# A change to a kernel

A Trainium2 kernel in raw Bass. Each change is traced through the code before it is run; then its result is given, and at the end why.

## The inputs

The reference program's inputs, by name, type and shape:

~~~text
x: float32 [4, 512, 512]
ctx_512: float32 [4, 512, 128]
L0_xattn_W0: float32 [8, 128, 64]
L0_xattn_a_self0: float32 [8, 64]
L0_xattn_a_neigh0: float32 [8, 64]
L0_xattn_b0: float32 [8, 64]
L0_xattn_W1: float32 [8, 512, 64]
L0_xattn_a_self1: float32 [8, 64]
L0_xattn_a_neigh1: float32 [8, 64]
L0_xattn_b1: float32 [8, 64]
L0_ffn_gate_w: float32 [64, 512]
L0_ffn_gate_up_proj: float32 [64, 512, 384]
L0_ffn_down_proj: float32 [64, 192, 512]
L0_ffn_shared_gate_w: float32 [384, 512]
L0_ffn_shared_up_w: float32 [384, 512]
L0_ffn_shared_down_w: float32 [512, 384]
~~~

## The kernel

This version passes the check below. Parts that the changes do not touch are left out, as marked.

~~~python
from contextlib import ExitStack
import concourse.bass as bass
import concourse.mybir as mybir
F32 = mybir.dt.float32
U32 = mybir.dt.uint32
I32 = mybir.dt.int32
ALU = mybir.AluOpType
ACT = mybir.ActivationFunctionType
AX_X = mybir.AxisListType.X
RMAX = bass.bass_isa.ReduceOp.max
P = 128
B, N, D = 4, 512, 512
FIN, H, O = 128, 8, 64
T = B * N
NT = T // P
TB = N // P
KC = D // P
E, TOPK, CAP = 64, 6, 128
I = 192
IH = I // 2
SI = 2 * I
SC = SI // P
ROW = D + E
# ... lines 24 to 28 left out
HALF = T // 2
# ... lines 30 to 38 left out
def allocate(nc, ctx, k):
    def sb(name, shape, dt=F32):
        return ctx.enter_context(nc.sbuf_tensor(name, shape, dt))
    k.x = sb("x", [P, NT, D])
    k.ident = sb("ident", [P, P])
    k.ones = sb("ones", [P, P])
    k.flag = sb("flag", [1, 1], I32)
# ... lines 46 to 51 stand in the diff
        def sb(name, shape, dt=F32):
            return ctx.enter_context(nc.sbuf_tensor(name, shape, dt))
        def sem(name):
            return ctx.enter_context(nc.semaphore(name))
        w0 = sb("w0", [P, H * O])
        w1 = sb("w1", [P, KC, H * O])
        absw = sb("absw", [P, KC + 1, H * O])
        b0t = sb("b0t", [P, KC])
        b1bc = sb("b1bc", [P, H * O])
        nodes = sb("nodes", [P, NT, FIN])
        small = sb("small", [H, 5, O])
        bounds = sb("bounds", [H, 8])
        bounds_max = sb("bounds_max", [H, 4])
# ... lines 65 to 68 left out
        top = sb("top", [P, NT, 8])
        top_ix = sb("top_ix", [P, NT, 8], U32)
        node = sb("node", [P, NT], U32)
        node2 = sb("node2", [P, NT], U32)
        bn = sb("bn", [P, NT, 6])
        mv = sb("mv", [P, NT, 2])
        rstd = sb("rstd", [P, NT])
        gap = sb("gap", [P, NT])
        lead = sb("lead", [P, NT])
        mhalf = sb("mhalf", [P, NT])
# ... lines 79 to 90 stand in the diff
        x_in = [sem(f"x_in{b}") for b in range(B)]
        nodes_in = [sem(f"nodes_in{b}") for b in range(B)]
        w_in, small_in, w1_in = sem("w_in"), sem("small_in"), sem("w1_in")
        consts = sem("consts")
        vch = sem("vch")
        node_ready, node2_in = sem("node_ready"), sem("node2_in")
        node_stored = [sem(f"node_stored{j}") for j in range(2)]
# ... lines 98 to 105 stand in the diff
        raw_in, wT_done, wT_sb = sem("raw_in"), sem("wT_done"), sem("wT_sb")
        bank = k.psum
        GT, L1, L2 = bank[0], bank[1:3], bank[3:5]
        CS = bank[5:7]
        WT = bank[1:3]
        wt = []
        for c in range(KC):
            wt.append(([gate_raw[:, :].rearrange("e (p c) -> e c p", c=KC)[:, c, :]], E, k.gateT[:, c, :]))
        for c in range(KC):
            for g in range(2):
                wt.append(([raw[:, g * SC + s, :].rearrange("q (p c) -> q c p", c=KC)[:, c, :] for s in range(SC)],
                           P, k.upT[:, c, g * SI:(g + 1) * SI]))
        for s in range(SC):
            wt.append(([raw_down[:, c, s * P:(s + 1) * P] for c in range(KC)], P, k.downT[:, s, :]))
        with nc.Block() as block:
            @block.sync
            def _(sp):
                def load_nodes(b):
                    sp.dma_start(nodes[:, b * TB:(b + 1) * TB, :],
                                 a["ctx"][b * N:(b + 1) * N, :].rearrange("(t p) f -> p t f", p=P)).then_inc(nodes_in[b], 16)
# ... lines 126 to 135 left out
                for c in range(KC):
                    sp.dma_start(w1[:, c, :].rearrange("f (h o) -> f h o", h=H),
                                 a["W1"][:, c * P:(c + 1) * P, :].rearrange("h f o -> f h o")).then_inc(w1_in, 16)
                sp.dma_start(b1bc[:], a["b1"].rearrange("h o -> (h o)").rearrange("(u d) -> u d", u=1)
                             .broadcast_to([P, H * O])).then_inc(w1_in, 16)
# ... lines 141 to 148 left out
                sp.dma_start(raw[:, 0:SC, :], a["sh_gate"].rearrange("(s p) d -> p s d", p=P)).then_inc(raw_in, 16)
                sp.dma_start(raw[:, SC:2 * SC, :], a["sh_up"].rearrange("(s p) d -> p s d", p=P)).then_inc(raw_in, 16)
                sp.dma_start(raw_down[:], a["sh_down"].rearrange("(c p) s -> p c s", p=P)).then_inc(raw_in, 16)
                for b in range(B):
                    sp.wait_ge(z2_ready, (b + 1) * TB)
                    sp.dma_start(a[f"feat_dram{b}"].rearrange("(t p) d -> p t d", p=P),
                                 feat[:, b % 2]).then_inc(feat_out[b % 2], 16)
            @block.gpsimd
            def _(pool):
                nc.gpsimd.memset(k.ident[:], 0.0).then_inc(pch, 1)
                pool.wait_ge(pch, 1)
                nc.gpsimd.affine_select(out=k.ident[:], in_=k.ident[:], compare_op=ALU.not_equal, fill=1.0,
# ... lines 161 to 166 stand in the diff
                                   node[:, b * TB:(b + 1) * TB], allow_slow_non_contiguous=True).then_inc(node_stored[b % 2], 16)
                def node_of_node(b):
                    pool.wait_ge(node_stored[b % 2], 16 * (b // 2 + 1))
# ... lines 170 to 173 left out
                store_node(0)
                for b in range(B):
                    if b + 1 < B:
                        store_node(b + 1)
                    node_of_node(b)
                pool.wait_ge(var_ready, 1)
                nc.gpsimd.tensor_tensor(rstd[:], rstd[:], mhalf[:], ALU.pow).then_inc(rstd_ready, 1)
                pool.wait_ge(node2_in, 16 * NT)
                for b in range(B):
                    pool.wait_ge(feat_out[b % 2], 16 * (b // 2 + 1))
                    if b:
                        pool.wait_ge(x2_ready, b * TB)
# ... lines 186 to 189 left out
                    for t in range(TB):
                        n = b * TB + t
                        pool.wait_ge(picked_in[t], 16 * (b + 1))
                        nc.gpsimd.tensor_tensor(k.x[:, n, :], k.x[:, n, :], picked[:, t, :], ALU.add).then_inc(x2_ready, 1)
                    if b == 2:
                        pool.wait_ge(bounds_ready, 1)
                        nc.gpsimd.partition_all_reduce(bounds_max[:, 0:3], bounds[:, 0:3], H, RMAX).then_inc(reduced, 1)
# ... lines 197 to 199 left out
            def _(pe):
                def first_layer(b):
# ... lines 202 to 204 left out
                    for t in range(TB):
                        last = nc.tensor.transpose(GT[:, t * P:(t + 1) * P], nodes[:, b * TB + t, :], k.ident[:])
                    last.then_inc(gT_done, 1)
                    pe.wait_ge(gT_sb, b + 1)
# ... lines 209 to 215 stand in the diff
                    for t in range(TB):
                        n = b * TB + t
                        if n >= 2:
                            pe.wait_ge(s2_ready, n - 1)
                        for c in range(KC):
                            if t == 0:
                                pe.wait_ge(h1_ready, b * KC + c + 1)
                            last = nc.tensor.matmul(L2[t % 2][:], h1T[:, b % 2, c, t * P:(t + 1) * P], w1[:, c, :],
                                                    start=(c == 0), stop=(c == KC - 1))
                        last.then_inc(l2_done, 1)
                pe.wait_ge(consts, 1)
# ... lines 227 to 229 left out
                for b in range(B):
                    if b + 1 < B:
# ... lines 232 to 240 left out
                for j, (parts, r, dst) in enumerate(wt):
                    if j >= 2:
                        pe.wait_ge(wT_sb, j - 1)
                    for q, src in enumerate(parts):
                        last = nc.tensor.transpose(WT[j % 2][:, q * r:(q + 1) * r], src, k.ident[0:r, 0:r])
                    last.then_inc(wT_done, 1)
            @block.scalar
            def _(act):
                def first_layer(b):
                    act.wait_ge(gT_done, b + 1)
                    if b >= 2:
                        act.wait_ge(l1_done, (b - 1) * KC)
                    nc.scalar.activation(ctxT[:, b % 2, :], GT[:], ACT.Copy).then_inc(gT_sb, 1)
                    for c in range(KC):
# ... lines 255 to 262 stand in the diff
                for b in range(B):
                    if b + 1 < B:
                        first_layer(b + 1)
                    for t in range(TB):
# ... lines 267 to 274 stand in the diff
                            act.wait_ge(w1_in, 16 * (KC + 1))
                            nc.scalar.activation(absw[:, t, :], w1[:, t, :], ACT.Abs).then_inc(absw_done, 1)
# ... lines 277 to 282 left out
                    if b == 2:
                        act.wait_ge(gT_done, B)
# ... lines 285 to 289 left out
            def _(dve):
                chain = [0]
                def link(ins):
                    chain[0] += 1
                    ins.then_inc(vch, 1)
                    dve.wait_ge(vch, chain[0])
                def first_layer(b):
# ... lines 297 to 319 stand in the diff
                        last = nc.vector.max(top[:, t, :], k.x[:, t, :])
                    link(last)
                    for t in range(b * TB, (b + 1) * TB):
                        last = nc.vector.max_index(top_ix[:, t, :], top[:, t, :], k.x[:, t, :])
                    link(last)
                    nc.vector.tensor_copy(node[:, b * TB:(b + 1) * TB], top_ix[:, b * TB:(b + 1) * TB, 0]).then_inc(node_ready, 1)
                def second_layer(b, moments):
                    for t in range(TB):
                        n = b * TB + t
                        for j in moments[t]:
# ... lines 330 to 336 stand in the diff
                first_layer(0)
                largest(0)
# ... lines 339 to 345 left out
                dve.wait_ge(bn_ready, NT)
                for t in range(NT):
                    last = nc.vector.bn_aggr(mv[:, t, :], bn[:, t, :])
                link(last)
                nc.vector.tensor_scalar(rstd[:], mv[:, :, 1], EPS, None, ALU.add).then_inc(var_ready, 1)
# ... lines 351 to 353 left out
                nc.vector.tensor_tensor(bounds[:, 0:1], bounds[:, 3:4], bounds[:, 4:5], ALU.add)
                nc.vector.tensor_tensor(bounds[:, 1:2], bounds[:, 5:6], bounds[:, 6:7], ALU.add)
# ... lines 356 to 361 left out
                dve.wait_ge(rstd_ready, 1)
# ... lines 363 to 386 left out
def general_block(nc, k, a):
    with ExitStack() as ctx:
        def sb(name, shape, dt=F32):
            return ctx.enter_context(nc.sbuf_tensor(name, shape, dt))
# ... lines 391 to 397 left out
        rstd = sb("g_rstd", [P, TB])
        mhalf = sb("g_mhalf", [P, TB])
        mask = sb("g_mask", [P, TB, N])
        inT = sb("g_inT", [P, KC, N])
        feat = sb("g_feat", [P, TB, H * O])
# ... lines 403 to 413 left out
        bank = k.psum
# ... lines 415 to 428 left out
        def load_weights(sp):
            sp.dma_start(w0[:, 0, :].rearrange("f (h o) -> f h o", h=H), a["W0"].rearrange("h f o -> f h o")).then_inc(loaded, 16)
# ... lines 431 to 433 left out
            for j, name in enumerate(("a_self0", "a_neigh0", "b0", "a_self1", "a_neigh1", "b1")):
                sp.dma_start(avec[:, j, :], a[name].rearrange("h o -> (h o)").rearrange("(u d) -> u d", u=1)
                             .broadcast_to([P, H * O])).then_inc(loaded, 16)
# ... lines 437 to 485 left out
        with nc.Fori(0, B) as b:
            def load(sp):
                sp.dma_start(xg[:], a["x"][bass.ds(b, 1)].rearrange("u (t p) d -> p (u t) d", p=P)).then_inc(nodes_in, 16)
                sp.dma_start(cg[:], a["ctx"][bass.ds(b * N, N), :].rearrange("(t p) f -> p t f", p=P)).then_inc(nodes_in, 16)
# ... lines 490 to 492 left out
            stage(vector=each(lambda t: nc.vector.bn_stats(bn[:, t, :], xg[:, t, :])),
                  tensor=each(lambda t: nc.tensor.transpose(bank[0][:, t * P:(t + 1) * P], cg[:, t, :], k.ident[:])))
            stage(vector=each(lambda t: nc.vector.bn_aggr(mv[:, t, :], bn[:, t, :])),
                  scalar=lambda: nc.scalar.activation(inT[:, 0, :], bank[0][:], ACT.Copy))
            stage(vector=lambda: nc.vector.tensor_scalar(rstd[:], mv[:, :, 1], EPS, None, ALU.add))
            stage(gpsimd=lambda: nc.gpsimd.tensor_tensor(rstd[:], rstd[:], mhalf[:], ALU.pow))
            stage(vector=each(lambda t: nc.vector.tensor_scalar(work[:, t, :], xg[:, t, :], mv[:, t, 0:1], rstd[:, t:t + 1],
                                                                ALU.subtract, ALU.mult)))
            stage(vector=lambda: nc.vector.tensor_scalar(flat(mask[:]), flat(work[:]), -1.0, 1.0, ALU.mult, ALU.add))
            stage(vector=lambda: nc.vector.tensor_scalar(flat(mask[:]), flat(mask[:]), MASK_VAL, None, ALU.mult))
            layer(1, w0, 0)
            stage(tensor=each(lambda q: nc.tensor.transpose(bank[q // TB][:, (q % TB) * P:(q % TB + 1) * P],
                                                            o[:, q % TB, (q // TB) * P:(q // TB + 1) * P], k.ident[:]), KC * TB))
            stage(scalar=each(lambda c: nc.scalar.activation(inT[:, c, :], bank[c][:], ACT.Copy), KC))
            layer(KC, w1, 3)
            stage(vector=lambda: nc.vector.tensor_tensor(k.x[:, bass.ds(b * TB, TB), :], xg[:], o[:], ALU.add))
def experts_block(nc, k, a):
    with ExitStack() as ctx:
        def sb(name, shape, dt=F32):
            return ctx.enter_context(nc.sbuf_tensor(name, shape, dt))
        def sem(name):
            return ctx.enter_context(nc.semaphore(name))
        bank = k.psum
        gateT, upT, downT = k.gateT, k.upT, k.downT
        bn = sb("bn_c", [P, 2, TB, 6])
        mv = sb("mv_c", [P, 2, TB, 2])
        rstd = sb("rstd_c", [P, 2, TB])
        mhalf = sb("mhalf_c", [P, TB])
        rows = sb("rows", [P, 2, TB, ROW])
        xnT = sb("xnT", [P, KC, T])
        top = sb("top_c", [P, TB, 8])
        nmax = sb("nmax", [P, TB])
        lg = sb("lg", [P, TB, E])
        ex = sb("ex", [P, TB, E])
        esum = sb("esum", [P, TB])
        rsum = sb("rsum", [P, TB])
        key = sb("key", [P, TB, E])
        ktop = sb("ktop", [P, TB, 8])
# ... lines 531 to 549 stand in the diff
        gxT = sb("gxT", [P, 2, KC, P])
        slot_w = sb("slot_w", [P, 2, 1])
# ... lines 552 to 554 left out
        y = sb("y", [P, 2, D])
        idx_g = sb("idx_g", [P, U, 1], U32)
# ... lines 557 to 563 stand in the diff
        logits, nmax_ready, exp_done, rows_full, left_ready, leftT_done, val_ready = (
            sem(s) for s in ("logits", "nmax_ready", "exp_done", "rows_full", "left_ready", "leftT_done", "val_ready"))
        cand_ready, both_in, slots_ready, slotsT_done, table_ready = (
            sem(s) for s in ("cand_ready", "both_in", "slots_ready", "slotsT_done", "table_ready"))
        sup_done, sg_ready, shid_ready, sdn_done, x3_ready, x3_out = (
            sem(s) for s in ("sup_done", "sg_ready", "shid_ready", "sdn_done", "x3_ready", "x3_out"))
        w_in = [sem(f"ew_in{u}") for u in range(U)]
        g_in = [sem(f"eg_in{u}") for u in range(U)]
# ... lines 572 to 578 stand in the diff
                    w = a[name]
                    return w[e] if isinstance(e, int) else w[bass.ds(e, 1)].rearrange("u r n -> (u r) n")
# ... lines 581 to 583 left out
            def _(sp):
                for u in range(U):
                    load_expert(sp, u, u)
                for b in range(B):
                    sp.wait_ge(rows_full, b + 1)
                    sp.dma_start(a["rows_dram"][b * N:(b + 1) * N, :].rearrange("(t p) r -> p t r", p=P),
                                 rows[:, b % 2]).then_inc(rows_out[b % 2], 16)
                sp.wait_ge(cand_ready, 1)
                sp.dma_start(both[:, 0:CAP], cand[0:E, :]).then_inc(both_in, 16)
                sp.dma_start(both[:, CAP:2 * CAP], cand[E:2 * E, :]).then_inc(both_in, 16)
                for b in range(B):
                    sp.wait_ge(x3_ready, (b + 1) * TB)
                    sp.dma_start(a["out"][b * N:(b + 1) * N, :].rearrange("(t p) d -> p t d", p=P),
                                 k.x[:, b * TB:(b + 1) * TB, :]).then_inc(x3_out, 16)
                with sp.Fori(1, E // U) as i:
                    for u in range(U):
                        sp.wait_ge(dn_done, (i - 1) * U + u + 1)
                        load_expert(sp, i * U + u, u)
# ... lines 602 to 615 stand in the diff
                def scatter(e, u):
                    if not (isinstance(e, int) and e == 0):
                        if due(e * 16):
                            pool.wait_ge(scat, e * 16)
                        pool.sem_inc(pool_passed, 1)
                    nc.gpsimd.tensor_copy(idx_s[:, u % 2, :], table[:, bass.ds(e, 1)]).then_inc(y_free, 1)
# ... lines 622 to 624 left out
                    pool.indirect_dma_start(a["out"][:, :], bass.IndirectOffsetOnAxis(ap=idx_s[:, u % 2, :], axis=0),
                                            y[:, u % 2, :], None, compute_op=ALU.add).then_inc(scat, 16)
                pool.wait_ge(table_ready, 1)
                for j in range(2):
                    pool.wait_ge(rows_out[j], 16 * B // 2)
                for e in range(U - 1):
                    nc.gpsimd.tensor_copy(idx_g[:, e, :], table[:, e:e + 1]).then_inc(pidx, 1)
# ... lines 632 to 634 left out
                def gather_ahead(n, i, u):
# ... lines 636 to 642 left out
                    nc.gpsimd.tensor_copy(idx_g[:, s, :], table[:, bass.ds(e, 1)]).then_inc(pidx, 1)
# ... lines 644 to 653 left out
                pool.wait_ge(x3_out, 16 * B)
                for i in turns(pool, E // U - 1):
                    turn(i, False)
                turn(E // U - 1, True)
                pool.wait_ge(scat, 16 * E)
            @block.tensor
            def _(pe):
                def gate(b):
                    for t in range(TB):
                        n = b * TB + t
                        pe.wait_ge(xn_ready, n + 1)
                        if n >= 2:
                            pe.wait_ge(xT_sb, n - 1)
                        for c in range(KC):
# ... lines 668 to 689 stand in the diff
                    for t in range(TB):
                        n = b * TB + t
                        if n >= 2:
                            pe.wait_ge(x3_ready, n - 1)
# ... lines 694 to 723 stand in the diff
                    for c in range(KC):
                        last = nc.tensor.transpose(GT[u % 2][:, c * P:(c + 1) * P], gx[:, u % U, c * P:(c + 1) * P], k.ident[:])
# ... lines 726 to 750 left out
                pe.wait_ge(table_ready, 1)
                pe.wait_ge(x3_ready, NT)
# ... lines 753 to 755 left out
                with pe.Fori(1, E // U - 1) as i:
                    for u in range(U):
                        step(i, u, False, False)
                for u in range(U):
                    step(E // U - 1, u, False, u == U - 1)
                down(E - 1, U - 1)
            @block.scalar
            def _(act):
                def transposed(b):
                    for t in range(TB):
                        n = b * TB + t
                        act.wait_ge(xT_done, n + 1)
                        nc.scalar.activation(xnT[:, :, n * P:(n + 1) * P], XT[t % 2][:].rearrange("p (c q) -> p c q", c=KC),
                                             ACT.Copy).then_inc(xT_sb, 1)
                def gate_exp(b):
                    act.wait_ge(nmax_ready, b + 1)
                    if b:
                        act.wait_ge(rows_full, b)
                    for t in range(TB):
# ... lines 775 to 798 stand in the diff
                                         ACT.Copy).then_inc(gxT_ready, 1)
                def step(i, u, last_step):
# ... lines 801 to 804 left out
                    nc.scalar.activation(eg[:], bank[4 + u % 2][:, 0:I], ACT.Silu).then_inc(eg_ready, 1)
# ... lines 806 to 808 left out
                for i in turns(act, E // U - 1):
                    for u in range(U):
                        step(i, u, False)
                for u in range(U):
# ... lines 813 to 819 stand in the diff
                    ins.then_inc(vch, 1)
                    dve.wait_ge(vch, chain[0])
                def moments(b):
                    for t in range(TB):
                        last = nc.vector.bn_stats(bn[:, b % 2, t, :], k.x[:, b * TB + t, :])
                    link(last)
                    for t in range(TB):
                        last = nc.vector.bn_aggr(mv[:, b % 2, t, :], bn[:, b % 2, t, :])
                    link(last)
                    nc.vector.tensor_scalar(rstd[:, b % 2], mv[:, b % 2, :, 1], EPS, None, ALU.add).then_inc(var_ready, 1)
                def norm(b):
                    dve.wait_ge(rstd_ready, b + 1)
                    if b >= 2:
                        dve.wait_ge(rows_out[b % 2], 16)
                        dve.wait_ge(xT_done, (b - 1) * TB)
                    for t in range(TB):
                        nc.vector.tensor_scalar(
                            rows[:, b % 2, t, 0:D].rearrange("q (c p) -> q c p", c=KC),
                            k.x[:, b * TB + t, :].rearrange("q (p c) -> q c p", c=KC),
                            mv[:, b % 2, t, 0:1], rstd[:, b % 2, t:t + 1], ALU.subtract, ALU.mult).then_inc(xn_ready, 1)
                def route(b):
# ... lines 841 to 847 stand in the diff
                    link(last)
                    nc.vector.tensor_scalar(nmax[:], top[:, :, 0], -1.0, None, ALU.mult).then_inc(nmax_ready, 1)
                    for t in range(TB):
                        last = nc.vector.tensor_scalar(key[:, t, :], lg[:, t, :], top[:, t, 0:1], EXP_FLOOR,
                                                       ALU.subtract, ALU.max)
                    link(last)
                    for t in range(TB):
                        last = nc.vector.max(ktop[:, t, :], key[:, t, :])
                    link(last)
                    for t in range(TB):
                        nc.vector.match_replace(krep[:, t, :], ktop[:, t, :], key[:, t, :], -1000.0)
                        last = nc.vector.max_index(kix[:, t, :], ktop[:, t, :], key[:, t, :])
                    link(last)
                    nc.vector.tensor_copy(kixf[:], kix[:])
                    link(nc.vector.tensor_scalar(krep[:], krep[:], -500.0, None, ALU.is_gt))
                    for j in (TOPK, TOPK + 1):
                        for t in range(TB):
                            last = nc.vector.scalar_tensor_tensor(krep[:, t, :], iota_e[:], kixf[:, t, j:j + 1],
                                                                  krep[:, t, :], ALU.is_equal, ALU.add)
                        link(last)
                    nc.vector.tensor_copy(left[:, b * TB * E:(b + 1) * TB * E],
                                          krep[:].rearrange("p t e -> p (t e)")).then_inc(left_ready, 1)
                    dve.wait_ge(exp_done, b + 1)
                    nc.vector.reciprocal(rsum[:], esum[:])
                    link(nc.vector.scalar_tensor_tensor(ex[:], krep[:], 0.0, ex[:], ALU.is_equal, ALU.mult))
                    for t in range(TB):
                        last = nc.vector.tensor_scalar(rows[:, b % 2, t, D:ROW], ex[:, t, :], rsum[:, t:t + 1], None, ALU.mult)
# ... lines 875 to 885 stand in the diff
                    nc.vector.tensor_tensor(k.x[:, n, :], SD[t % 2][:], k.x[:, n, :], ALU.add).then_inc(x3_ready, 1)
                def extract(r):
                    link(nc.vector.max(cand[:, r * 8:(r + 1) * 8], val[:]))
                    last = nc.vector.match_replace(val[:], cand[:, r * 8:(r + 1) * 8], val[:], 0.0)
                    if r == R - 1:
                        last.then_inc(cand_ready, 1)
                    else:
                        link(last)
                def merge(r):
                    link(nc.vector.max(slots[:, r * 8:(r + 1) * 8], both[:]))
                    if r < R - 1:
                        link(nc.vector.match_replace(both[:], slots[:, r * 8:(r + 1) * 8], both[:], 0.0))
                R = CAP // 8
                moments(0)
                moments(1)
                norm(0)
                norm(1)
                route(0)
# ... lines 904 to 954 stand in the diff
                    nc.vector.tensor_scalar(y[:, u % 2, :], bank[6][:], slot_w[:, u % 2, :], None, ALU.mult).then_inc(y_ready, 1)
                def step(i, u, first):
# ... lines 957 to 965 left out
                    nc.vector.tensor_tensor(hid[:].rearrange("s j p -> s p j"), bank[4 + u % 2][:, I:2 * I].rearrange("s (p j) -> s p j", j=2),
                                            eg[:].rearrange("s (p j) -> s p j", j=2), ALU.mult).then_inc(hid_ready, 1)
# ... lines 968 to 970 left out
                    nc.vector.tensor_copy(hidT[:, u % 2, :, :].rearrange("p j q -> p (j q)"), bank[3][0:IH, 0:2 * P]).then_inc(hidT_ready, 1)
                for u in range(U):
                    step(0, u, u == 0)
                with dve.Fori(1, E // U) as i:
# ... lines 975 to 1012 left out
~~~

## The check

Each version is built for the chip and then run in the instruction-level simulator with its race detector on. The run must end, and the outputs must be finite and agree with the reference within bounds. A version can fail by a data race, a semaphore race, a deadlock, NaN or inf, wrong values, a read of memory that it has not written, or a refusal by the build. The simulator fills memory that was never written with NaN and refuses most reads of bytes that still belong to an earlier tile.

## Change 1, to the kernel above

~~~diff
--- before.py
+++ after.py
@@ -46,6 +46,8 @@
     k.gateT = sb("gateT", [P, KC, E])
     k.upT = sb("upT", [P, KC, 2 * SI])
     k.downT = sb("downT", [P, SC, D])
+    k.iota_e = sb("iota_e", [P, E])
+    k.order = sb("order", [P, HALF])
     k.psum = [ctx.enter_context(nc.psum_tensor(f"bank{i}", [P, 512], F32)) for i in range(8)]
 def attention_block(nc, k, a):
     with ExitStack() as ctx:
@@ -79,12 +81,14 @@
         ctxT = sb("ctxT", [P, 2, N])
         h1T = sb("h1T", [P, 2, KC, N])
         ex1 = sb("ex1", [P, 2, N])
-        em1 = sb("em1", [P, 2, N])
+        re1 = sb("re1", [P, 2, N])
         s2 = sb("s2", [P, 2, H * O])
         ex2 = sb("ex2", [P, 2, H * O])
-        em2 = sb("em2", [P, 2, H * O])
+        re2 = sb("re2", [P, 2, H * O])
         feat = sb("feat", [P, 2, TB, H * O])
         picked = sb("picked", [P, TB, H * O])
+        iota_ei = sb("iota_ei", [P, E], I32)
+        order_i = sb("order_i", [P, HALF], I32)
         gate_raw = sb("gate_raw", [E, D])
         raw = sb("raw", [P, 2 * SC, D])
         raw_down = sb("raw_down", [P, KC, SI])
@@ -98,8 +102,8 @@
         feat_out = [sem(f"feat_out{j}") for j in range(2)]
         picked_in = [sem(f"picked_in{t}") for t in range(TB)]
         gT_done, gT_sb = sem("gT_done"), sem("gT_sb")
-        l1_done, l1_exp, l1_em, h1_ready = (sem(s) for s in ("l1_done", "l1_exp", "l1_em", "h1_ready"))
-        l2_done, s2_ready, l2_exp, em2_ready, z2_ready, x2_ready = (sem(s) for s in ("l2_done", "s2_ready", "l2_exp", "em2_ready", "z2_ready", "x2_ready"))
+        l1_done, l1_exp, h1_ready = (sem(s) for s in ("l1_done", "l1_exp", "h1_ready"))
+        l2_done, s2_ready, l2_exp, z2_ready, x2_ready = (sem(s) for s in ("l2_done", "s2_ready", "l2_exp", "z2_ready", "x2_ready"))
         absw_done, colsum_done, abs_small, bounds_ready, reduced, rstd_ready, var_ready, rows_ready = (
             sem(s) for s in ("absw_done", "colsum_done", "abs_small", "bounds_ready", "reduced", "rstd_ready", "var_ready", "rows_ready"))
         pch, bn_ready = sem("pch"), sem("bn_ready")
@@ -161,6 +165,14 @@
                                         base=0, pattern=[[-1, P]], channel_multiplier=1)
                 nc.gpsimd.memset(k.ones[:], 1.0)
                 nc.gpsimd.memset(mhalf[:], -0.5).then_inc(consts, 1)
+                nc.gpsimd.iota(iota_ei[:], pattern=[[1, E]], base=0, channel_multiplier=0).then_inc(pch, 1)
+                for u in range(2):
+                    pool.wait_ge(pch, u + 2)
+                    nc.gpsimd.iota(order_i[u * E:(u + 1) * E, :], pattern=[[-2 * P, NT // 2], [-1, P]],
+                                   base=3 * T - u * P, channel_multiplier=0).then_inc(pch, 1)
+                pool.wait_ge(pch, 4)
+                nc.gpsimd.tensor_copy(k.iota_e[:], iota_ei[:])
+                nc.gpsimd.tensor_copy(k.order[:], order_i[:])
                 def store_node(b):
                     pool.wait_ge(node_ready, b + 1)
                     pool.dma_start(a[f"node_dram{b}"].rearrange("(t p) u -> p (t u)", p=P),
@@ -209,7 +221,7 @@
                     for c in range(KC):
                         m = b * KC + c
                         if m >= 2:
-                            pe.wait_ge(h1_ready, m - 1)
+                            pe.wait_ge(l1_exp, m - 1)
                         nc.tensor.matmul(L1[c % 2][:], w0[:, c * P:(c + 1) * P], ctxT[:, b % 2, :],
                                          start=True, stop=True).then_inc(l1_done, 1)
                 def second_layer(b):
@@ -255,8 +267,9 @@
                         m = b * KC + c
                         act.wait_ge(l1_done, m + 1)
                         if m >= 2:
-                            act.wait_ge(l1_em, m - 1)
-                        nc.scalar.activation(ex1[:, c % 2, :], L1[c % 2][:], ACT.Exp,
+                            act.wait_ge(h1_ready, m - 1)
+                        nc.scalar.activation(ex1[:, c % 2, :], L1[c % 2][:], ACT.Exp, bias=b0t[:, c:c + 1])
+                        nc.scalar.activation(re1[:, c % 2, :], L1[c % 2][:], ACT.Relu,
                                              bias=b0t[:, c:c + 1]).then_inc(l1_exp, 1)
                 act.wait_ge(w_in, 32)
                 first_layer(0)
@@ -267,8 +280,9 @@
                         n = b * TB + t
                         act.wait_ge(s2_ready, n + 1)
                         if n >= 2:
-                            act.wait_ge(em2_ready, n - 1)
-                        nc.scalar.activation(ex2[:, t % 2, :], s2[:, t % 2, :], ACT.Exp).then_inc(l2_exp, 1)
+                            act.wait_ge(z2_ready, n - 1)
+                        nc.scalar.activation(ex2[:, t % 2, :], s2[:, t % 2, :], ACT.Exp)
+                        nc.scalar.activation(re2[:, t % 2, :], s2[:, t % 2, :], ACT.Relu).then_inc(l2_exp, 1)
                         if b == 0 and t == 0:
                             nc.scalar.activation(absw[:, KC, :], w0[:], ACT.Abs).then_inc(absw_done, 1)
                         if b == 0:
@@ -297,23 +311,17 @@
                     for c in range(KC):
                         m = b * KC + c
                         dve.wait_ge(l1_exp, m + 1)
-                        if m >= 2:
-                            dve.wait_ge(h1_ready, m - 1)
-                        nc.vector.tensor_scalar(em1[:, c % 2, :], ex1[:, c % 2, :], 1.0, -1.0,
-                                                ALU.min, ALU.add).then_inc(l1_em, 1)
-                        dve.wait_ge(l1_em, m + 1)
                         if b >= 2 and c == 0:
                             dve.wait_ge(l2_done, (b - 1) * TB)
-                        nc.vector.scalar_tensor_tensor(h1T[:, b % 2, c, :], L1[c % 2][:], b0t[:, c:c + 1],
-                                                       em1[:, c % 2, :], ALU.add, ALU.max).then_inc(h1_ready, 1)
+                        nc.vector.scalar_tensor_tensor(h1T[:, b % 2, c, :], ex1[:, c % 2, :], -1.0,
+                                                       re1[:, c % 2, :], ALU.add, ALU.min).then_inc(h1_ready, 1)
                 def elu2(n):
                     b, t, s = n // TB, n % TB, n % 2
                     dve.wait_ge(l2_exp, n + 1)
-                    nc.vector.tensor_scalar(em2[:, s, :], ex2[:, s, :], 1.0, -1.0, ALU.min, ALU.add).then_inc(em2_ready, 1)
-                    dve.wait_ge(em2_ready, n + 1)
                     if b >= 2 and t == 0:
                         dve.wait_ge(feat_out[b % 2], 16)
-                    nc.vector.tensor_tensor(feat[:, b % 2, t, :], s2[:, s, :], em2[:, s, :], ALU.max).then_inc(z2_ready, 1)
+                    nc.vector.scalar_tensor_tensor(feat[:, b % 2, t, :], ex2[:, s, :], -1.0, re2[:, s, :],
+                                                   ALU.add, ALU.min).then_inc(z2_ready, 1)
                 def largest(b):
                     dve.wait_ge(x_in[b], 16)
                     for t in range(b * TB, (b + 1) * TB):
@@ -330,7 +338,7 @@
                             nc.vector.bn_stats(bn[:, j, :], k.x[:, j, :]).then_inc(bn_ready, 1)
                         dve.wait_ge(l2_done, n + 1)
                         if n >= 2:
-                            dve.wait_ge(z2_ready, n - 1)
+                            dve.wait_ge(l2_exp, n - 1)
                         nc.vector.tensor_tensor(s2[:, t % 2, :], L2[t % 2][:], b1bc[:], ALU.add).then_inc(s2_ready, 1)
                         if n:
                             elu2(n - 1)
@@ -531,19 +539,16 @@
         kix = sb("kix", [P, TB, 8], U32)
         kixf = sb("kixf", [P, TB, 8])
         krep = sb("krep", [P, TB, E])
-        iota_e = sb("iota_e", [P, E])
-        iota_ei = sb("iota_ei", [P, E], I32)
+        iota_e, order = k.iota_e, k.order
         left = sb("left", [P, NT * E])
-        order_i = sb("order_i", [P, HALF], I32)
-        order = sb("order", [P, HALF])
         val = sb("val", [P, HALF])
         cand = sb("cand", [P, CAP])
         both = sb("both", [E, 2 * CAP])
         slots = sb("slots", [E, CAP])
         late = sb("late", [E, CAP])
         table = sb("table", [P, E], U32)
-        sg = sb("sg", [P, N])
-        shid = sb("shid", [P, SC, N])
+        sg = sb("sg", [P, 2, N])
+        shid = sb("shid", [P, 2, SC, N])
         gu_w = sb("gu_w", [P, U, KC, 2 * I])
         dn_w = sb("dn_w", [IH, U, 2, D])
         gx = sb("gx", [P, U, ROW])
@@ -557,7 +562,7 @@
         idx_s = sb("idx_s", [P, 2, 1], U32)
         lg_ready = sem("lg_ready")
         rows_out = [sem(f"rows_out{j}") for j in range(2)]
-        cc, vch = sem("cc"), sem("vch_c")
+        vch = sem("vch_c")
         pool_passed = sem("pool_passed")
         var_ready, rstd_ready, xn_ready, xT_done, xT_sb = (
             sem(s) for s in ("var_ready_c", "rstd_ready_c", "xn_ready", "xT_done", "xT_sb"))
@@ -572,7 +577,8 @@
         pidx, gT_done, gxT_ready, w_copied, gu_done, eg_ready, hid_ready, hT_done, hidT_ready, dn_done, y_ready, y_free, scat = (
             sem(s) for s in ("pidx", "egT_done", "gxT_ready", "w_copied", "gu_done", "eg_ready", "hid_ready",
                              "hT_done", "hidT_ready", "dn_done", "y_ready", "y_free", "scat"))
-        XT, LG, UP, SD = bank[0:2], bank[2:4], bank[4:6], bank[6:8]
+        XT, LG, UP, SD = bank[0:2], bank[2], bank[3:7], bank[0:2]
+        LEFT = (bank[2], bank[7])
         with nc.Block() as block:
             def load_expert(sp, e, u):
                 def of(name):
@@ -602,14 +608,6 @@
             @block.gpsimd
             def _(pool):
                 nc.gpsimd.memset(mhalf[:], -0.5)
-                nc.gpsimd.iota(iota_ei[:], pattern=[[1, E]], base=0, channel_multiplier=0).then_inc(cc, 1)
-                for u in range(2):
-                    pool.wait_ge(cc, u + 1)
-                    nc.gpsimd.iota(order_i[u * E:(u + 1) * E, :], pattern=[[-2 * P, NT // 2], [-1, P]],
-                                   base=3 * T - u * P, channel_multiplier=0).then_inc(cc, 1)
-                pool.wait_ge(cc, 3)
-                nc.gpsimd.tensor_copy(iota_e[:], iota_ei[:])
-                nc.gpsimd.tensor_copy(order[:], order_i[:]).then_inc(cc, 1)
                 for b in range(B):
                     pool.wait_ge(var_ready, b + 1)
                     nc.gpsimd.tensor_tensor(rstd[:, b % 2], rstd[:, b % 2], mhalf[:], ALU.pow).then_inc(rstd_ready, 1)
@@ -668,22 +666,23 @@
                             last = nc.tensor.transpose(XT[t % 2][:, c * P:(c + 1) * P], rows[:, b % 2, t, c * P:(c + 1) * P],
                                                        k.ident[:])
                         last.then_inc(xT_done, 1)
-                    if b >= 2:
-                        pe.wait_ge(lg_ready, b - 1)
+                    if b:
+                        pe.wait_ge(lg_ready, b)
                     for t in range(TB):
                         n = b * TB + t
                         pe.wait_ge(xT_sb, n + 1)
                         for c in range(KC):
-                            last = nc.tensor.matmul(LG[b % 2][:, t * E:(t + 1) * E], xnT[:, c, n * P:(n + 1) * P],
+                            last = nc.tensor.matmul(LG[:, t * E:(t + 1) * E], xnT[:, c, n * P:(n + 1) * P],
                                                     gateT[:, c, :], start=(c == 0), stop=(c == KC - 1))
                     last.then_inc(logits, 1)
                 def shared_up(b, s):
-                    if b + s:
-                        pe.wait_ge(sg_ready, b * SC + s)
-                        pe.wait_ge(shid_ready, b * SC + s)
+                    m = b * SC + s
+                    if m >= 2:
+                        pe.wait_ge(sg_ready, m - 1)
+                        pe.wait_ge(shid_ready, m - 1)
                     for g in range(2):
                         for c in range(KC):
-                            last = nc.tensor.matmul(UP[g][:], upT[:, c, g * SI + s * P:g * SI + (s + 1) * P],
+                            last = nc.tensor.matmul(UP[2 * (m % 2) + g][:], upT[:, c, g * SI + s * P:g * SI + (s + 1) * P],
                                                     xnT[:, c, b * N:(b + 1) * N], start=(c == 0), stop=(c == KC - 1))
                         last.then_inc(sup_done, 1)
                 def shared_down(b):
@@ -694,30 +693,37 @@
                         for s in range(SC):
                             if t == 0:
                                 pe.wait_ge(shid_ready, b * SC + s + 1)
-                            last = nc.tensor.matmul(SD[t % 2][:], shid[:, s, t * P:(t + 1) * P], downT[:, s, :],
+                            last = nc.tensor.matmul(SD[t % 2][:], shid[:, b % 2, s, t * P:(t + 1) * P], downT[:, s, :],
                                                     start=(s == 0), stop=(s == SC - 1))
                         last.then_inc(sdn_done, 1)
-                def shared(b):
-                    for s in range(SC):
-                        shared_up(b, s)
-                        if b == 2 and s == 0:
-                            pe.wait_ge(left_ready, B)
-                            for j in range(NT // 2):
-                                last = nc.tensor.transpose(bank[j // 4][:, (j % 4) * P:(j % 4 + 1) * P],
-                                                           left[:, j * 2 * E:(j + 1) * 2 * E], k.ident[:])
-                                if j % 4 == 3:
-                                    last.then_inc(leftT_done, 1)
-                    shared_down(b)
                 gate(0)
-                shared(0)
                 gate(1)
+                shared_up(0, 0)
+                shared_up(0, 1)
                 gate(2)
-                shared(1)
+                shared_up(0, 2)
                 gate(3)
-                shared(2)
-                shared(3)
+                shared_up(1, 0)
+                pe.wait_ge(xT_sb, NT)
+                shared_down(0)
+                shared_up(1, 1)
+                pe.wait_ge(left_ready, B)
+                for j in range(NT // 2):
+                    last = nc.tensor.transpose(LEFT[j // 4][:, (j % 4) * P:(j % 4 + 1) * P],
+                                               left[:, j * 2 * E:(j + 1) * 2 * E], k.ident[:])
+                    if j % 4 == 3:
+                        last.then_inc(leftT_done, 1)
+                shared_up(1, 2)
+                shared_down(1)
+                for s in range(SC):
+                    shared_up(2, s)
+                shared_down(2)
+                shared_up(3, 0)
                 pe.wait_ge(slots_ready, 1)
-                nc.tensor.transpose(bank[2][:, 0:E], slots[:], k.ident[0:E, 0:E]).then_inc(slotsT_done, 1)
+                nc.tensor.transpose(bank[7][:, 0:E], slots[:], k.ident[0:E, 0:E]).then_inc(slotsT_done, 1)
+                shared_up(3, 1)
+                shared_up(3, 2)
+                shared_down(3)
                 GT, GU, HT, DN = bank[0:2], bank[4:6], bank[3], bank[6]
                 def transposes(n, u, i1):
                     pe.wait_ge(g_in[u % U], 16 * i1)
@@ -775,24 +781,29 @@
                         last = nc.scalar.activation(ex[:, t, :], lg[:, t, :], ACT.Exp, bias=nmax[:, t:t + 1],
                                                     accum_out=esum[:, t:t + 1])
                     last.then_inc(exp_done, 1)
-                def silu(b):
-                    for s in range(SC):
-                        act.wait_ge(sup_done, b * (2 * SC) + 2 * s + 1)
-                        if b + s:
-                            act.wait_ge(shid_ready, b * SC + s)
-                        nc.scalar.activation(sg[:], UP[0][:], ACT.Silu).then_inc(sg_ready, 1)
+                def silu(b, s):
+                    m = b * SC + s
+                    act.wait_ge(sup_done, 2 * m + 1)
+                    if m >= 2:
+                        act.wait_ge(shid_ready, m - 1)
+                    nc.scalar.activation(sg[:, m % 2, :], UP[2 * (m % 2)][:], ACT.Silu).then_inc(sg_ready, 1)
                 transposed(0)
+                transposed(1)
                 gate_exp(0)
-                silu(0)
-                transposed(1)
+                silu(0, 0)
+                silu(0, 1)
                 transposed(2)
                 gate_exp(1)
+                silu(0, 2)
+                transposed(3)
                 gate_exp(2)
-                silu(1)
-                transposed(3)
+                silu(1, 0)
                 gate_exp(3)
-                silu(2)
-                silu(3)
+                silu(1, 1)
+                silu(1, 2)
+                for b in (2, 3):
+                    for s in range(SC):
+                        silu(b, s)
                 def gx_copy(n, u):
                     act.wait_ge(gT_done, n + 1)
                     nc.scalar.activation(gxT[:, u % 2, :, :].rearrange("p c q -> p (c q)"), bank[u % 2][:],
@@ -813,7 +824,6 @@
                     step(E // U - 1, u, u == U - 1)
             @block.vector
             def _(dve):
-                dve.wait_ge(cc, 4)
                 chain = [0]
                 def link(ins):
                     chain[0] += 1
@@ -841,7 +851,7 @@
                     dve.wait_ge(logits, b + 1)
                     if b:
                         dve.wait_ge(exp_done, b)
-                    nc.vector.tensor_copy(lg[:].rearrange("p t e -> p (t e)"), LG[b % 2][:, 0:TB * E]).then_inc(lg_ready, 1)
+                    nc.vector.tensor_copy(lg[:].rearrange("p t e -> p (t e)"), LG[:, 0:TB * E]).then_inc(lg_ready, 1)
                     dve.wait_ge(lg_ready, b + 1)
                     for t in range(TB):
                         last = nc.vector.max(top[:, t, :], lg[:, t, :])
@@ -875,11 +885,12 @@
                     last.then_inc(rows_full, 1)
                     dve.wait_ge(rows_full, b + 1)
                 def shared_up(b, s):
-                    dve.wait_ge(sup_done, b * (2 * SC) + 2 * s + 2)
-                    dve.wait_ge(sg_ready, b * SC + s + 1)
-                    if s == 0 and b:
-                        dve.wait_ge(sdn_done, b * TB)
-                    nc.vector.tensor_tensor(shid[:, s, :], UP[1][:], sg[:], ALU.mult).then_inc(shid_ready, 1)
+                    m = b * SC + s
+                    dve.wait_ge(sup_done, 2 * m + 2)
+                    dve.wait_ge(sg_ready, m + 1)
+                    if s == 0 and b >= 2:
+                        dve.wait_ge(sdn_done, (b - 1) * TB)
+                    nc.vector.tensor_tensor(shid[:, b % 2, s, :], UP[2 * (m % 2) + 1][:], sg[:, m % 2, :], ALU.mult).then_inc(shid_ready, 1)
                 def shared_down(b, t):
                     n = b * TB + t
                     dve.wait_ge(sdn_done, n + 1)
@@ -904,51 +915,50 @@
                 moments(2)
                 shared_up(0, 0)
                 norm(2)
+                route(1)
                 moments(3)
                 shared_up(0, 1)
+                norm(3)
                 shared_up(0, 2)
+                route(2)
+                shared_up(1, 0)
+                route(3)
                 for t in range(TB):
                     shared_down(0, t)
-                route(1)
-                norm(3)
-                route(2)
-                for s in range(SC):
-                    shared_up(1, s)
-                for t in range(TB):
-                    shared_down(1, t)
-                route(3)
-                shared_up(2, 0)
+                shared_up(1, 1)
                 for q in range(2):
                     dve.wait_ge(leftT_done, q + 1)
-                    link(nc.vector.scalar_tensor_tensor(val[:, q * 512:(q + 1) * 512], bank[q][:], -2.0 * T,
+                    link(nc.vector.scalar_tensor_tensor(val[:, q * 512:(q + 1) * 512], LEFT[q][:], -2.0 * T,
                                                         order[:, q * 512:(q + 1) * 512], ALU.mult, ALU.add))
                 rounds = iter(range(R))
                 for _ in range(2):
                     extract(next(rounds))
-                shared_up(2, 1)
-                for _ in range(2):
-                    extract(next(rounds))
-                shared_up(2, 2)
+                shared_up(1, 2)
                 for t in range(TB):
                     extract(next(rounds))
-                    shared_down(2, t)
+                    shared_down(1, t)
                 for s in range(2):
                     for _ in range(3):
                         extract(next(rounds))
-                    shared_up(3, s)
+                    shared_up(2, s)
                 for r in rounds:
                     extract(r)
-                shared_up(3, 2)
+                shared_up(2, 2)
                 dve.wait_ge(both_in, 32)
-                for r in range(0, R):
-                    merge(r)
-                    if r % 4 == 3:
-                        shared_down(3, r // 4)
+                for t in range(TB):
+                    for r in range(4 * t, 4 * t + 4):
+                        merge(r)
+                    shared_down(2, t)
                 link(nc.vector.tensor_scalar(late[:], slots[:], float(T) + 0.5, 2.0 * T, ALU.is_gt, ALU.mult))
                 link(nc.vector.scalar_tensor_tensor(late[:], late[:], float(T), slots[:], ALU.add, ALU.subtract))
                 nc.vector.tensor_copy(slots[:], late[:]).then_inc(slots_ready, 1)
+                shared_up(3, 0)
                 dve.wait_ge(slotsT_done, 1)
-                nc.vector.tensor_copy(table[:], bank[2][:, 0:E]).then_inc(table_ready, 1)
+                nc.vector.tensor_copy(table[:], bank[7][:, 0:E]).then_inc(table_ready, 1)
+                shared_up(3, 1)
+                shared_up(3, 2)
+                for t in range(TB):
+                    shared_down(3, t)
                 def scaled(n, u):
                     dve.wait_ge(dn_done, n + 1)
                     dve.wait_ge(y_free, n + 1)
~~~

### Trace

1. Hunks in order.
 - allocate: `k.iota_e` (256 B per partition) and `k.order` (4096 B) become kernel-wide.
 - attention buffers: `em1`/`em2` become `re1`/`re2`; `iota_ei`, `order_i` are added; semaphores `l1_em`, `em2_ready` go.
 - attention Pool: the iotas and two copies arrive, counted on `pch`.
 - PE `first_layer`: waits `l1_exp` instead of `h1_ready`.
 - ACT: an added Relu after each Exp, in both layers.
 - DVE: ELU becomes one `scalar_tensor_tensor`; the `s2` guard becomes `l2_exp`.
 - experts buffers: `sg` and `shid` doubled; `cc` removed.
 - PSUM: XT and SD in banks 0-1, LG in 2, UP in 3-6, LEFT in 2 and 7.
 - experts Pool: the iota block and its `cc` waits are removed.
 - PE, ACT, DVE in experts: reordered gate, shared and silu work.

2. Is the new ELU the same function? `(ex + -1) min relu`. For x > 0, exp(x)-1 is at least x and relu is x, so the result is x. For x < 0, relu is 0 and exp(x)-1 is negative, so it wins. An inf in exp is cut by min, and the old code made the same exp. Values close.

3. Layer 1 slots. PE at m=2 waits `l1_exp` 1, given by the Relu of m=0, the last reader of L1[0]; Exp precedes it on ACT, whose queue the Trainium skill's PSUM page calls strict FIFO. ACT at m=2 waits `h1_ready` 1, so the DVE read of `ex1`/`re1` slot 0 is over. At m=15 the counts are 14 and 14. DVE waits `l1_exp` m+1, covering both operands. The `h1T` guard on `l2_done` stays. Closed.

4. Layer 2. DVE writes `s2` slot n%2 after `l2_exp` n-1, from the Relu of n-2; ACT writes `ex2`/`re2` after `z2_ready` n-1, from elu2 of n-2. For n=2 both need 1, and elu2(0) runs after s2(1). No cycle appears.

5. Attention iotas: `pch` is 1 after the first memset, 2 after `iota_ei`, then 3 and 4. The waits 2, 3, 4 match, so the copies read finished integers. The copies carry no increment. Does DVE in experts see `k.order`? The Pool later issues the `pow` with `.then_inc(rstd_ready, 1)`, and DVE in attention runs `dve.wait_ge(rstd_ready, 1)`; DVE therefore follows a later Pool instruction, the form that the old single `cc` increment after two copies also took. Closed as far as printed.

6. Space. Attention gains about 8.5 KiB, to roughly 176 KiB of what is listed. Experts gains 8 KiB for `sg` and `shid` and loses the two integer tiles. `U` is not printed; with 4 the listed buffers come to about 203,200 B against roughly 208 KiB (212,992 B). No overflow follows.

7. PE order against DVE and ACT. gate(1) transposes need norm(1), issued before route(0); its LG matmuls wait `lg_ready` 1, from route(0). ACT does transposed(1) before gate_exp(0), and those transposes precede the LG wait, so no cycle. shared_up(0,0) and (0,1) have no waits. gate(2) needs norm(2), after DVE shared_up(0,0), which needs `sup_done` 2 and `sg_ready` 1: available. route(1) needs `exp_done` 2, after ACT transposed(2): available. shared_up(0,2), m=2, waits 1 and 1. gate(3) transposes follow norm(3); its LG waits `lg_ready` 3 from route(2), whose gate_exp(2) follows transposed(3). shared_up(1,0) waits 2 and 2. route(3) needs gate_exp(3), after silu(1,0). All advance.

8. Bank turnover. SD in banks 0-1 follows `pe.wait_ge(xT_sb, NT)`, the last XT read. Bank 2 for LEFT follows `left_ready` 4, which DVE gives after its fourth LG copy. Bank 7 for the slots transpose follows `slots_ready`, after DVE read LEFT[1]. UP at m=2 reuses banks 3, 4 after `sg_ready` 1 and `shid_ready` 1. At m=11, 10 and 10 cover m=9. Expert banks follow `x3_ready` NT. Closed.

9. `shid` slot 0 for b=2 waits `sdn_done` 4; slot 1 for b=3 waits 8. Tail: PE runs shared_up(3,0), waits `slots_ready`, transposes; DVE gives `slots_ready`, does shared_up(3,0), waits `slotsT_done`. PE needs nothing more from DVE between. Early `table_ready` only lets the gathers begin, and scatters still wait `x3_out`. Closed.

10. The removed Pool block takes waits with it. Remaining: `nc.gpsimd.memset(mhalf[:], -0.5)` with no increment, then `pool.wait_ge(var_ready, b + 1)`, then `tensor_tensor(rstd[:, b % 2], rstd[:, b % 2], mhalf[:], ALU.pow)`. What orders the read of `mhalf_c` after its write? Before, the Pool waited `cc` 1, 2 and 3 on iotas issued after the memset, so its completion was known. Now `var_ready` 1 comes from DVE moments(0), which reads only `k.x` and waits on nothing of this Pool block. DVE's `cc` wait is gone as well. The hunk is contiguous, so no hidden line lies between.

11. Does program order on the Pool suffice? Elsewhere it is not trusted: memset of `k.ident` is followed by `pool.wait_ge(pch, 1)` before the affine_select on the same bytes, and `pool.wait_ge(pch, 4)` stands before the integer copies. In attention, `mhalf` reaches its `pow` through `consts`, PE, `l2_done`, DVE and `var_ready`; no such chain exists here. The Trainium skill's GPSIMD page says completion gates only what waits on the instruction's semaphore and does not hold back the next Pool instruction; its stale-read case is between different cores, while here each core reads its own partitions. Silicon may well be right; a detector that demands a semaphore path has none for this pair at b=0.

12. Weighing: arithmetic, slots, banks and progress close. An open pair is the memset of `mhalf_c` against the first `pow`, unordered on every schedule. The forecast is a data race report there; the doubt is whether same-engine Pool order is accepted.

Verdict before the run: it fails with a data race (chance of passing: 34 in 100).

### Result

The version failed with a data race.

~~~text
RaceCondition: Single-core race (core 0)
READ(mhalf_c) without proper synchronization with prior op WRITE(mhalf_c) which is Pool instruction #72, but this READ is only synchronized with Pool instructions through #71.
Prior Instruction I-2459 :  PL Memset out=[dt.float32@mhalf_c_set:[[4, 128], [1, 4]]] mode=Const constant=3204448256 
Current Instruction I-2461 :  PL TensorTensor wait:S[var_ready_c]>=1 out=[dt.float32@rstd_c_set:[[8, 128], [1, 4]]] in=[dt.float32@rstd_c_set:[[8, 128], [1, 4]], dt.float32@mhalf_c_set:[[4, 128], [1, 4]]] op=AluOpType.pow  update:S[rstd_ready_c]++1
~~~

## Trying a fix

Step 10 found it. The message pairs the Pool memset of `mhalf_c`, instruction #72, with the `pow` that waits only for `var_ready_c` at least 1 and is covered through #71. Restoring `cc` with one increment on the memset and one Pool wait supplies the missing order.

~~~diff
--- before.py
+++ after.py
@@ -563,5 +563,5 @@
         lg_ready = sem("lg_ready")
         rows_out = [sem(f"rows_out{j}") for j in range(2)]
-        vch = sem("vch_c")
+        cc, vch = sem("cc"), sem("vch_c")
         pool_passed = sem("pool_passed")
         var_ready, rstd_ready, xn_ready, xT_done, xT_sb = (
@@ -608,5 +608,6 @@
             @block.gpsimd
             def _(pool):
-                nc.gpsimd.memset(mhalf[:], -0.5)
+                nc.gpsimd.memset(mhalf[:], -0.5).then_inc(cc, 1)
+                pool.wait_ge(cc, 1)
                 for b in range(B):
                     pool.wait_ge(var_ready, b + 1)
~~~

The memset raises `cc` to 1 and the Pool waits for that 1 before all four `pow` instructions, so the named pair is ordered. The wait depends on nothing from another engine and cannot close a cycle. One semaphore returns, while the change removed `l1_em` and `em2_ready`; no buffer grows. The remaining risk is a later fault in the reordered experts work, which the early stop could have hidden; the printed counts and bank turnovers close. Chance of passing: 84 in 100.

The patched version passed the check.

The pass confirms that the memset–`pow` pair was the fault and that the reordered experts work hid no second one; the patched version was not run on a chip. The patch cures it with one increment and one Pool wait, and takes back no reordering. `pool.wait_ge(cc, 1)` could equally stand after the first `var_ready` wait, just before the `pow`.

## Why change 1 failed

The rule comes from the check's message: a Pool read of bytes that an earlier Pool instruction wrote needs a wait that covers that write or an explicit drain, and Pool program order is not counted. Before the change the `cc` waits gave this: they counted iotas issued after the memset, so they covered it although it had no increment of its own.

On a chip, the Trainium skill's GPSIMD page says that completion does not hold back the next Pool instruction, and its measured stale read is between different cores. Memset and `pow` both cover all 128 partitions, so each core reads only what it wrote itself, which is not the case of that stale read.

The trace in hindsight. Steps 10 and 11 decided it: the removed waits, then the lack of any semaphore path. Step 5 is false in part. It calls the new form the one that the old single `cc` increment took; the old increment sat on the `order` copy itself, whereas the new copies carry none and the printed path runs through the later `rstd_ready` increment. The patched version keeps that form and passed. Step 6 rests on an assumed `U` of 4, and its experts total is too high: the printed buffers then come to about 199,600 B, not 203,200 B, which leaves its conclusion standing. The result settles step 12's doubt about whether same-engine Pool order is accepted: for this pair it is not. The deadlock and slot checks of steps 3, 4 and 7 to 9 agree with the pass of the patched version, which keeps those lines.

To carry over. When a block of Pool instructions with waits is moved out, check each earlier Pool write that no remaining wait covers, by its own increment or by that of a later Pool instruction: the removed waits may have been what ordered it before a later Pool read.
